# A change to a kernel

A Trainium2 kernel in raw Bass. Each change is traced through the code before it is run; then its result is given, and at the end why.

## The inputs

The reference program's inputs, by name, type and shape:

~~~text
L0_attn_x: float32 [4, 2048, 256]
L0_attn_rkv_w: float32 [1536, 256]
L0_attn_out_w: float32 [256, 512]
L0_attn_time_decay: float32 [256]
L0_attn_time_first: float32 [256]
L0_attn_time_decay_rev: float32 [256]
L0_attn_time_first_rev: float32 [256]
L0_ffn_gate_w: float32 [32, 256]
L0_ffn_gate_b: float32 [32]
L0_ffn_w1: float32 [32, 257, 1024]
L0_ffn_w2: float32 [32, 1025, 256]
L1_attn_wq: float32 [256, 256]
L1_attn_wk: float32 [256, 256]
L1_attn_wv: float32 [256, 256]
L1_ffn_router_prob: float32 [4, 512, 4]
L1_ffn_norm_w: float32 [256]
L1_ffn_norm_b: float32 [256]
L1_ffn_q_w: float32 [256, 256]
L1_ffn_q_b: float32 [256]
L1_ffn_k_w: float32 [256, 256]
L1_ffn_k_b: float32 [256]
L1_ffn_v_w: float32 [256, 256]
L1_ffn_v_b: float32 [256]
L1_ffn_o_w: float32 [256, 256]
L1_ffn_o_b: float32 [256]
~~~

## The kernel

This version passes the check below. Parts that the changes do not touch are left out, as marked.

~~~python
from contextlib import ExitStack
import concourse.bass as bass
from concourse import mybir
F32 = mybir.dt.float32
F32R = mybir.dt.float32r
ALU = mybir.AluOpType
ACT = mybir.ActivationFunctionType
AX_X = mybir.AxisListType.X
P = 128
B, T, D = 4, 2048, 256
TOK = B * T
GT = 512
J = GT // P
NG = TOK // GT
CC = D // P
EPS = 1e-5
def wait(eng, sem, value, step=None):
    if isinstance(value, int):
        if value > 0:
            eng.wait_ge(sem, value)
        return
    eng.wait_ge(sem, value)
    if step is not None:
        eng.sem_inc(step, 1)
# ... lines 25 to 37 left out
    def __init__(self, eng, sem, per_round, step=None):
        self.eng, self.sem, self.per, self.step = eng, sem, per_round, step
# ... lines 40 to 48 left out
    def link(self, ins, apart=False):
# ... lines 50 to 53 left out
class Mem:
    def __init__(self, nc, ctx, tag):
        self.nc, self.ctx, self.tag, self.sems = nc, ctx, tag, []
        ctx.callback(self.clear)
    def clear(self):
        self.nc.clear_and_free_semaphores(self.sems)
        self.nc.all_engine_barrier()
    def sb(self, name, shape, dt=F32):
        return self.ctx.enter_context(self.nc.sbuf_tensor(f"{self.tag}_{name}", shape, dt))
    def ps(self, name, shape, dt=F32):
        return self.ctx.enter_context(self.nc.psum_tensor(f"{self.tag}_{name}", shape, dt))
    def sem(self, name):
        self.sems.append(self.nc.alloc_semaphore(name=f"{self.tag}_{name}"))
        return self.sems[-1]
def group(v, g):
    if isinstance(g, int):
        return v[g]
    n = len(v.shape)
    axes = " ".join("abcdef"[:n - 1])
    return v[bass.ds(g, 1)].rearrange(f"o {axes} -> (o a) {' '.join('abcdef'[1:n - 1])}")
def tokens(ap):
    return ap.rearrange("(g j p) n -> g p j n", j=J, p=P)
# ... lines 76 to 78 left out
        ins = nc.vector.bn_stats(stats[:, j, :], src[:, j, :])
    ch.link(ins, apart=True)
    for j in range(J):
        ins = nc.vector.bn_aggr(mv[:, j, :], stats[:, j, :])
# ... lines 83 to 88 left out
        ins = nc.vector.tensor_scalar(dst[:, j, :], src[:, j, :], mv[:, j, 0:1], rstd[:, j:j + 1],
                                      ALU.subtract, ALU.mult)
# ... lines 91 to 94 left out
        X = [m.sb(f"X{u}", [P, J, D]) for u in range(2)]
        XN = [m.sb(f"XN{u}", [P, J, D]) for u in range(2)]
        XT = [m.sb(f"XT{u}", [P, CC, GT]) for u in range(2)]
# ... lines 98 to 101 left out
        nhalf = m.sb("nhalf", [P, J])
        ident = m.sb("ident", [P, P])
        PT = [m.ps(f"PT{u}", [P, CC, GT]) for u in range(2)]
        loaded = [m.sem(f"loaded{u}") for u in range(2)]
        stored = [m.sem(f"stored{u}") for u in range(2)]
        const_ld, half_set, var_ready, rstd_ready, xn_ready = (m.sem(n) for n in (
            "const_ld", "half_set", "var_ready", "rstd_ready", "xn_ready"))
        turned, evac, dve_chain, pool_chain, dve_step, pool_step = (m.sem(n) for n in (
            "turned", "evac", "dve_chain", "pool_chain", "dve_step", "pool_step"))
        out_v = xnT_d.rearrange("c p (g t) -> g p c t", t=GT)
        block = ctx.enter_context(nc.Block())
        R = NG // 2
        @block.sync
        def _(sp):
            sp.dma_start(ident[:, :], ident_d).then_inc(const_ld, 16)
            def body(i):
                for u in range(2):
                    wait(sp, xn_ready, 2 * i + u - 1)
                    sp.dma_start(X[u][:, :, :], group(x_v, 2 * i + u)).then_inc(loaded[u], 16)
            peeled(sp, R, body)
# ... lines 122 to 174 left out
def phase_attention(nc, tag, H, DH, scale, qk_d, v_d, out_d, ident_d):
    N = B * H
    NBLK = T // P
    W = 512
# ... lines 179 to 182 left out
    VW = 32
# ... lines 184 to 255 left out
        ident = m.sb("ident", [P, P])
# ... lines 257 to 270 left out
        const_ld, preset, ring_put, ring_got, nm_ready, nmr_split, nmr_ready, mrow = (m.sem(n) for n in (
            "const_ld", "preset", "ring_put", "ring_got", "nm_ready", "nmr_split", "nmr_ready", "mrow"))
# ... lines 273 to 280 left out
        block = ctx.enter_context(nc.Block())
# ... lines 282 to 317 left out
            def store(it, s):
                wait(sp, norm_done, it + 1, sp_step)
                if TWO:
                    sp.dma_start(group(out_d, it), O[s % 2][:, :, :]).then_inc(ostored[s % 2], 16)
                    return
                for c in range(NCH):
                    sp.dma_start(group(out_d, it)[:, c * W:(c + 1) * W],
                                 O[s % 2][c * DH:(c + 1) * DH, :]).then_inc(ostored[s % 2], 16)
# ... lines 326 to 591 left out
def phase_wkv(nc, xnT_d, wT_d, decay_d, first_d, ident_d, ycat_d):
    TC = 1024
# ... lines 594 to 601 left out
        XT = [m.sb(f"XT{u}", [P, CC, T]) for u in range(2)]
# ... lines 603 to 606 left out
        ident = m.sb("ident", [P, P])
        PQ = [m.ps(f"PQ{q}", [P, TC]) for q in range(3)]
        NP = m.ps("NP", [P, TC])
        const_ld, w_exp, w_ready, proj, v_got, r_got, mscan, dd, relu, ex = (m.sem(n) for n in (
            "const_ld", "w_exp", "w_ready", "proj", "v_got", "r_got", "mscan", "dd", "relu", "ex"))
# ... lines 612 to 614 left out
        stored, x_ld = ([m.sem(f"{q}{u}") for u in range(2)] for q in ("stored", "x_ld"))
        x_v = xnT_d.rearrange("c p (b t) -> b p c t", t=T)
        y_v = ycat_d.rearrange("q p (b t) -> b q p t", t=T)
        block = ctx.enter_context(nc.Block())
# ... lines 619 to 637 left out
            def load(b):
                sp.dma_start(XT[b % 2][:, :, :], x_v[b]).then_inc(x_ld[b % 2], 16)
            def store(b, n):
                dr, h, c = UNITS[n]
                wait(sp, y_done, NU * b + n + 1)
                sp.dma_start(y_v[b][dr * CC + h, :, span(dr, c):span(dr, c) + TC],
                             Y[n % 2][:, :]).then_inc(stored[n % 2], 16)
# ... lines 645 to 732 left out
        def _(pool):
            for g in range(B * NU):
                s = g % 2
                wait(pool, p_done, g - 1)
                wait(pool, v_got, g + 1)
                wait(pool, carry, 3 * g + 2)
                wait(pool, ex, 4 * g + 2)
                nc.gpsimd.tensor_tensor(EV[s][:, :], E2S[s][:, :], V[s][:, :], ALU.mult).then_inc(pv, 1)
                wait(pool, n_put, g - 1)
                wait(pool, ex, 4 * g + 3)
                nc.gpsimd.tensor_tensor(T2[s][:, :], E2[s][:, :], V[s][:, :], ALU.mult).then_inc(pv, 1)
# ... lines 744 to 829 left out
EXPERTS = 32
HEADS1, DH1 = 16, 16
HEADS2, DH2 = 8, 32
def phase_rows(nc, tag, src_kind, src, x_d, xnew_d, ident_d, post_kind, post, xn_d=None):
    E4 = T // GT
    NL = 3 if post_kind == "sliced" else 2
    H, DH = (HEADS1, DH1) if post_kind == "rope" else (HEADS2, DH2)
    with ExitStack() as ctx:
        m = Mem(nc, ctx, tag)
        X = [m.sb(f"X{u}", [P, J, D]) for u in range(2)]
        XN = [m.sb(f"XN{u}", [P, J, D]) for u in range(2)]
        TMP = m.sb("TMP", [P, J, D])
        XT = [m.sb(f"XT{u}", [P, CC, GT]) for u in range(2)]
        stats, mv, veps, rstd = ([m.sb(f"{q}{k}", [P, J] + e) for k in range(NL)]
                                 for q, e in (("stats", [6]), ("mv", [2]), ("veps", []), ("rstd", [])))
        nhalf = m.sb("nhalf", [P, J])
        ident = m.sb("ident", [P, P])
        PT = m.ps("PT", [P, CC, GT])
        if src_kind != "heads":
            PA = m.ps("PA", [P, J, D])
# ... lines 850 to 862 left out
        else:
            VW = 32
            WQ = m.sb("WQ", [P, CC, 3 * D])
            HI = [m.sb(f"HI{u}", [P, 4, GT], F32R) for u in range(2)]
            LO = [m.sb(f"LO{u}", [P, 4, GT], F32R) for u in range(2)]
            VB = [m.sb(f"VB{u}", [P, H, J, VW]) for u in range(2)]
        if post_kind == "rope":
            ROPE = m.sb("ROPE", [P, T // P, 2, 2, DH // 2])
            RT = [m.sb(f"RT{k}", [P, 2, H, DH // 2]) for k in range(4)]
            QR = [m.sb(f"QR{u}", [P, J, 2, H, DH]) for u in range(2)]
            QF = [m.sb(f"QF{u}", [P, GT]) for u in range(2)]
            QK = [m.ps(f"QK{u}", [P, 2 * D]) for u in range(2)]
            PV = m.ps("PV", [P, 2, D])
            PQ = m.ps("PQ", [P, GT])
        if post_kind == "sliced":
# ... lines 878 to 882 left out
            PV = m.ps("PV", [P, J, D])
# ... lines 884 to 889 left out
        a_ld, x_ld, x_st, n_st, l_st = ([m.sem(f"{n}{u}") for u in range(2)]
# ... lines 891 to 896 left out
        block = ctx.enter_context(nc.Block())
        def a_tile(u, j):
            return PA[:, j, :] if src_kind != "heads" else A[u][:, :, j, :]
        def before(b, e, k=1):
# ... lines 901 to 906 left out
        def _(sp):
# ... lines 908 to 925 left out
            def load(b, e):
# ... lines 927 to 942 left out
            def store(b, e):
                g, u = E4 * b + e, e % 2
                wait(sp, xnew, g + 1, sstep)
                sp.dma_start(group(tokens(xnew_d), g), X[u][:, :, :]).then_inc(x_st[u], 16)
                if xn_d is not None:
                    wait(sp, xn_ready, g + 1, sstep)
                    sp.dma_start(group(tokens(xn_d), g), XN[u][:, :, :]).then_inc(n_st[u], 16)
            def store_post(b, e):
# ... lines 951 to 955 left out
                else:
                    wait(sp, split_done, 4 * g + 4, sstep)
                    qk = group(post[-2].rearrange("a l (b h) d t -> b a l (h d) t", b=B), b)
# ... lines 959 to 983 left out
        def _(pool):
# ... lines 985 to 1002 left out
            def split(b, e, ks):
                g, u = E4 * b + e, e % 2
                for k in ks:
                    if k == 0:
                        wait(pool, l_st[u], stored_by(b, e), pstep)
                    wait(pool, qk_got, 4 * g + k + 1, pstep)
                    nc.gpsimd.tensor_copy(HI[u][:, k, :], QF[k % 2][:, :]).then_inc(hi_done, 1)
                    wait(pool, hi_done, 4 * g + k + 1)
                    nc.gpsimd.tensor_tensor(LO[u][:, k, :], QF[k % 2][:, :], HI[u][:, k, :].bitcast(F32),
                                            ALU.subtract).then_inc(split_done, 1)
# ... lines 1013 to 1027 left out
        def _(pe):
            pe.wait_ge(const_ld, 16 * NCONST)
            def source(b, e):
# ... lines 1031 to 1044 left out
            def turn(b, e):
                g, u = E4 * b + e, e % 2
                S = XI if post_kind == "sliced" else XN
                wait(pe, inner, g + 1)
                wait(pe, xt, g)
                for c in range(CC):
                    for j in range(J):
                        ins = nc.tensor.transpose(PT[:, c, j * P:(j + 1) * P],
                                                  S[u][:, j, c * P:(c + 1) * P], ident[:, :])
                ins.then_inc(turned, 1)
            def project(b, e):
# ... lines 1056 to 1099 left out
            def turn_qk(b, e, k):
                g, u = E4 * b + e, e % 2
                a, c = divmod(k, CC)
                if k == 0:
                    wait(pe, post_done, J * (g + 1), pe_step)
                wait(pe, qk_got, 4 * g + k, pe_step)
                hs = slice(c * (H // CC), (c + 1) * (H // CC))
                for j in range(J):
                    ins = nc.tensor.transpose(PQ[:, j * P:(j + 1) * P], QR[u][:, j, a, hs, :], ident[:, :])
                ins.then_inc(qk_put, 1)
# ... lines 1110 to 1124 left out
        def _(act):
            act.wait_ge(const_ld, 16 * NCONST)
            def copy_turned(b, e):
                g, u = E4 * b + e, e % 2
                wait(act, turned, g + 1)
                if post_kind == "gate":
                    wait(act, proj, g - 1)
                else:
                    wait(act, vproj, V_PARTS * (g - 1))
                nc.scalar.activation(XT[u][:, :, :], PT[:, :, :], ACT.Copy).then_inc(xt, 1)
# ... lines 1135 to 1159 left out
            def take_qk(b, e, k):
                g = E4 * b + e
                wait(act, qk_put, 4 * g + k + 1)
                wait(act, split_done, 4 * g + k - 1)
                nc.scalar.activation(QF[k % 2][:, :], PQ[:, :], ACT.Copy).then_inc(qk_got, 1)
# ... lines 1165 to 1177 left out
        def _(dve):
# ... lines 1179 to 1198 left out
            def post_rope(b, e, js):
                g, u = E4 * b + e, e % 2
                for j in js:
                    blk = J * e + j
                    qk = QK[j % 2][:, :].rearrange("p (a h i r) -> p a h i r", a=2, h=H, r=2)
# ... lines 1204 to 1277 left out
def phase_sliced(nc, ao_d, x_d, xnew_d, xl_d, ident_d, w_d, bias_d, nw_d, nb_d, qk_d, v_d):
    E4 = T // GT
    NGR = B * E4
    H, DH = HEADS2, DH2
    NX = 3
    tag = "r6"
    with ExitStack() as ctx:
        m = Mem(nc, ctx, tag)
        A = [m.sb(f"A{u}", [P, HEADS1, J, DH1]) for u in range(NX)]
        X = [m.sb(f"X{u}", [P, J, D]) for u in range(NX)]
        XS, XN, XI = ([m.sb(f"{q}{u}", [P, J, D]) for u in range(2)] for q in ("XS", "XN", "XI"))
        XT = [m.sb(f"XT{u}", [P, CC, GT]) for u in range(2)]
        ST0, ST1 = (m.sb(q, [P, J, 6]) for q in ("ST0", "ST1"))
        MV0, MV1 = (m.sb(q, [P, J, 2]) for q in ("MV0", "MV1"))
        VE0, RS0 = (m.sb(q, [P, J]) for q in ("VE0", "RS0"))
        VE1 = m.sb("VE1", [P, 2, J])
        RS1 = [m.sb(f"RS1{u}", [P, 2, J]) for u in range(2)]
        NB0, NB1 = ([m.sb(f"{q}{u}", [P, J]) for u in range(2)] for q in ("NB0", "NB1"))
        nhalf = m.sb("nhalf", [P, 2, J])
        ident = m.sb("ident", [P, P])
        WQ, WS = (m.sb(q, [P, CC, 3 * D]) for q in ("WQ", "WS"))
# ... lines 1299 to 1304 left out
        HI = [m.sb(f"HI{u}", [P, 4, GT], F32R) for u in range(2)]
        LO = [m.sb(f"LO{u}", [P, 4, GT], F32R) for u in range(2)]
        VB = [m.sb(f"VB{u}", [P, H, J, DH]) for u in range(2)]
        PT = m.ps("PT", [P, CC, GT])
        PO = [m.ps(f"PO{a}", [P, CC, GT]) for a in range(2)]
        PV = m.ps("PV", [P, J, D])
        const_ld, half_set, stat0, stat1, var0, var1, eps0, eps1, rs0, rs1 = (m.sem(n) for n in (
            "const_ld", "half_set", "stat0", "stat1", "var0", "var1", "eps0", "eps1", "rs0", "rs1"))
        nb0_done, nb1_done, x_sum, xs_done, xn_done, xi_done, turned, xt, proj, vproj = (m.sem(n) for n in (
            "nb0_done", "nb1_done", "x_sum", "xs_done", "xn_done", "xi_done", "turned", "xt", "proj", "vproj"))
        hi_done, lo_done, v_done, nb_wide, w_scaled, b_put, b_done = (m.sem(n) for n in (
            "hi_done", "lo_done", "v_done", "nb_wide", "w_scaled", "b_put", "b_done"))
        a_ld, x_ld = ([m.sem(f"{n}{u}") for u in range(NX)] for n in ("a_ld", "x_ld"))
        xs_st, xn_st, l_st = ([m.sem(f"{n}{u}") for u in range(2)] for n in ("xs_st", "xn_st", "l_st"))
        block = ctx.enter_context(nc.Block())
# ... lines 1320 to 1322 left out
        def _(sp):
            def load(g):
                b, e = divmod(g, E4)
                u = g % NX
                ab = ao_d.rearrange("(b h) p n d -> b p h n d", b=B)[b]
                wait(sp, x_sum, g - NX + 1)
                sp.dma_start(A[u][:, :, :, :], ab[:, :, e * J:(e + 1) * J, :]).then_inc(a_ld[u], 16)
                wait(sp, xi_done, g - NX + 1)
                wait(sp, xs_done, g - NX + 1)
                wait(sp, xn_done, g - NX + 1)
                sp.dma_start(X[u][:, :, :], group(tokens(x_d), g)).then_inc(x_ld[u], 16)
            def store(g):
                u = g % 2
                wait(sp, xs_done, g + 1)
                sp.dma_start(group(tokens(xnew_d), g), XS[u][:, :, :]).then_inc(xs_st[u], 16)
                wait(sp, xn_done, g + 1)
                sp.dma_start(group(tokens(xl_d), g), XN[u][:, :, :]).then_inc(xn_st[u], 16)
            def store_qkv(g):
                b, e = divmod(g, E4)
                u = g % 2
                qk = qk_d.rearrange("a l (b h) d t -> b a l (h d) t", b=B)[b]
# ... lines 1344 to 1373 left out
        def _(pool):
            nc.gpsimd.memset(nhalf[:, :, :], -0.5).then_inc(half_set, 1)
            pool.wait_ge(half_set, 1)
            def scale0(g):
                wait(pool, var0, g + 1)
                nc.gpsimd.tensor_scalar(VE0[:, :], MV0[:, :, 1], EPS, None, ALU.add).then_inc(eps0, 1)
                wait(pool, eps0, g + 1)
                nc.gpsimd.tensor_tensor(RS0[:, :], VE0[:, :], nhalf[:, 0, :], ALU.pow).then_inc(rs0, 1)
            def scale1(g):
                wait(pool, var1, g + 1)
                nc.gpsimd.tensor_scalar(VE1[:, 0, :], MV1[:, :, 1], 1.0 + EPS, EPS * EPS, ALU.mult,
                                        ALU.add).then_inc(eps1, 1)
                nc.gpsimd.tensor_scalar(VE1[:, 1, :], MV1[:, :, 1], EPS, None, ALU.add).then_inc(eps1, 1)
                wait(pool, xn_done, g - 1)
                wait(pool, eps1, 2 * g + 2)
                nc.gpsimd.tensor_tensor(RS1[g % 2][:, :, :], VE1[:, :, :], nhalf[:, :, :], ALU.pow).then_inc(rs1, 1)
# ... lines 1390 to 1395 left out
        def _(pe):
# ... lines 1397 to 1409 left out
            def turn(g):
                wait(pe, xi_done, g + 1)
                wait(pe, xt, g)
                for c in range(CC):
                    for j in range(J):
                        ins = nc.tensor.transpose(PT[:, c, j * P:(j + 1) * P],
                                                  XI[g % 2][:, j, c * P:(c + 1) * P], ident[:, :])
                ins.then_inc(turned, 1)
            def project(g):
# ... lines 1419 to 1442 left out
        def _(act):
# ... lines 1444 to 1460 left out
            def copy_turned(g):
                wait(act, turned, g + 1)
                wait(act, vproj, g - 1)
                nc.scalar.activation(XT[g % 2][:, :, :], PT[:, :, :], ACT.Copy).then_inc(xt, 1)
            def high(g):
                e, u = g % E4, g % 2
                wait(act, l_st[u], 80 * (g // 2))
                for a in range(2):
                    wait(act, proj, 2 * g + a + 1)
                    for c in range(CC):
                        q = a * CC + c
                        nc.scalar.activation(HI[u][:, q, :], PO[a][:, c, :], ACT.Identity,
                                             bias=BCE[:, e, q:q + 1]).then_inc(hi_done, 1)
# ... lines 1474 to 1480 left out
        def _(dve):
            def stats_a(g):
                wait(dve, a_ld[g % NX], 16 * (g // NX + 1))
                for j in range(J):
                    ins = nc.vector.bn_stats(ST0[:, j, :], A[g % NX][:, :, j, :])
                ins.then_inc(stat0, 1)
                wait(dve, stat0, g + 1)
                for j in range(J):
                    ins = nc.vector.bn_aggr(MV0[:, j, :], ST0[:, j, :])
                ins.then_inc(var0, 1)
            def add(g):
                u = g % NX
                wait(dve, rs0, g + 1)
                wait(dve, x_ld[u], 16 * (g // NX + 1))
# ... lines 1495 to 1498 left out
                ins.then_inc(x_sum, 1)
                wait(dve, xs_done, g - 1)
                nc.vector.scalar_tensor_tensor(out=NB0[g % 2][:, :], in0=MV0[:, :, 0], scalar=-1.0, in1=RS0[:, :],
                                               op0=ALU.mult, op1=ALU.mult).then_inc(nb0_done, 1)
            def stats_x(g):
                wait(dve, x_sum, g + 1)
                for j in range(J):
                    ins = nc.vector.bn_stats(ST1[:, j, :], X[g % NX][:, j, :])
                ins.then_inc(stat1, 1)
                wait(dve, stat1, g + 1)
                for j in range(J):
                    ins = nc.vector.bn_aggr(MV1[:, j, :], ST1[:, j, :])
                ins.then_inc(var1, 1)
            def inner(g):
                u = g % 2
                wait(dve, rs1, g + 1)
                wait(dve, turned, g - 1)
                for j in range(J):
                    ins = nc.vector.tensor_scalar(XI[u][:, j, :], X[g % NX][:, j, :], MV1[:, j, 0:1],
                                                  RS1[u][:, 0, j:j + 1], ALU.subtract, ALU.mult)
                ins.then_inc(xi_done, 1)
                wait(dve, xn_done, g - 1)
                nc.vector.scalar_tensor_tensor(out=NB1[u][:, :], in0=MV1[:, :, 0], scalar=-1.0, in1=RS1[u][:, 1, :],
                                               op0=ALU.mult, op1=ALU.mult).then_inc(nb1_done, 1)
            def low(g):
                e, u = g % E4, g % 2
                wait(dve, l_st[u], 80 * (g // 2))
                for q in range(2 * CC):
                    a, c = divmod(q, CC)
                    wait(dve, hi_done, 4 * g + q + 1)
                    nc.vector.scalar_tensor_tensor(out=LO[u][:, q, :], in0=PO[a][:, c, :], scalar=BCE[:, e, q:q + 1],
                                                   in1=HI[u][:, q, :].bitcast(F32), op0=ALU.add,
                                                   op1=ALU.subtract).then_inc(lo_done, 1)
            def values(g):
                e, u = g % E4, g % 2
                wait(dve, vproj, g + 1)
                bv = BVE[:, e, :].rearrange("p (h d) -> p h d", d=DH).unsqueeze(2).to_broadcast([P, H, J, DH])
                nc.vector.tensor_tensor(VB[u][:, :, :, :], PV[:, :, :].rearrange("p j (h d) -> p h j d", d=DH),
                                        bv, ALU.add).then_inc(v_done, 1)
            stats_a(0)
            dve.wait_ge(const_ld, 16 * 6)
            for c in range(CC):
                nc.vector.tensor_copy(NBB[:, c, :], NB[:, c:c + 1].to_broadcast([P, P])).then_inc(nb_wide, 1)
            for c in range(CC):
                nc.vector.tensor_scalar(WS[:, c, :], WQ[:, c, :], NW[:, c:c + 1], None, ALU.mult).then_inc(w_scaled, 1)
            for g in range(NGR):
                add(g)
                stats_x(g)
                if g + 1 < NGR:
                    stats_a(g + 1)
                inner(g)
                if g == 0:
                    dve.wait_ge(b_put, 1)
                    nc.vector.tensor_tensor(BCE[:, :, :],
                                            PO[0][:, 0, 0:E4 * 2 * CC].rearrange("p (e q) -> p e q", q=2 * CC),
                                            BC[:, :].unsqueeze(1).to_broadcast([P, E4, 2 * CC]),
                                            ALU.add).then_inc(b_done, 1)
                    nc.vector.tensor_tensor(BVE[:, :, :], PV[:, :, :],
                                            BV[:, :].unsqueeze(1).to_broadcast([P, E4, D]), ALU.add).then_inc(b_done, 1)
                    dve.wait_ge(b_done, 2)
                else:
                    low(g - 1)
# ... lines 1561 to 1566 stand in the diff
    NE = EXPERTS
    EG = NE // 4
    BE = B * NE
    with ExitStack() as ctx:
        m = Mem(nc, ctx, "moe")
        LG = m.sb("LG", [BE, T])
        TOP = m.sb("TOP", [BE, 8])
        RP = m.sb("RP", [BE, T])
        nmax, total, rtotal = (m.sb(n, [BE, 1]) for n in ("nmax", "total", "rtotal"))
        WTS = m.sb("WTS", [P, NB, BE])
        XB = [m.sb(f"XB{u}", [P, NB, D]) for u in range(2)]
        MTS = m.sb("MTS", [P, CC, NE, B])
        ME = m.sb("ME", [P, CC, 4, B])
        PICK = m.sb("PICK", [NE, NE, B])
        PK = m.sb("PK", [NE, 4, B])
        W1 = [m.sb(f"W1{u}", [P, 4, CC, HID]) for u in range(2)]
        W2 = [m.sb(f"W2{u}", [P, 4, HC, D]) for u in range(2)]
        B1 = m.sb("B1", [NE, HID])
        B2 = m.sb("B2", [NE, D])
        HS = m.sb("HS", [P, HID])
        HT = m.sb("HT", [P, HC, 4, B])
        OS = m.sb("OS", [P, EG, D])
        ident = m.sb("ident", [P, P])
        PH = m.ps("PH", [P, HID])
        TP = m.ps("TP", [P, HC, P])
        PM = m.ps("PM", [P, 512])
        PO = m.ps("PO", [P, 512])
# ... lines 1594 to 1596 left out
        (const_ld, lg_ld, nmax_done, zeroed, exp_done, soft, w_done, w_st, wt_put,
         wt_got, mts_done, me_done, h_put, h_got, t_put, t_got, o_put,
         o_got, o_st, xb_used, sp_step, dve_step, pe_step, act_step) = (m.sem(n) for n in names)
        w1_ld, w2_ld, x_ld = ([m.sem(f"{n}{u}") for u in range(2)] for n in ("w1_ld", "w2_ld", "x_ld"))
# ... lines 1601 to 1603 left out
        block = ctx.enter_context(nc.Block())
        def part(v, eg, k):
# ... lines 1606 to 1609 left out
        def _(sp):
            sp.dma_start(LG[:, :], lg_d.rearrange("b e t -> (b e) t")).then_inc(lg_ld, 16)
            for b in range(2):
                sp.dma_start(XB[b][:, :, :], xb_v[b]).then_inc(x_ld[b], 16)
            for dst, ap in ((ident[:, :], ident_d), (PICK[:, :, :], pick_d), (B1[:, :], w1_d[:, D, :]),
                            (B2[:, :], w2_d[:, HID, :])):
                sp.dma_start(dst, ap).then_inc(const_ld, 16)
            def load(eg, u):
                wait(sp, h_put, eg - 1, sp_step)
                for k in range(4):
                    sp.dma_start(W1[u][:, k, :, :], part(w1_v, eg, k)).then_inc(w1_ld[u], 16)
                wait(sp, o_put, eg - 1, sp_step)
                for k in range(4):
                    sp.dma_start(W2[u][:, k, :, :], part(w2_v, eg, k)).then_inc(w2_ld[u], 16)
            for eg in range(2):
                load(eg, eg)
            for b in range(2, B):
                sp.wait_ge(xb_used, b - 1)
                sp.dma_start(XB[b % 2][:, :, :], xb_v[b]).then_inc(x_ld[b % 2], 16)
            sp.wait_ge(w_done, 1)
            sp.dma_start(w_d.rearrange("b e t -> (b e) t"), LG[:, :]).then_inc(w_st, 16)
# ... lines 1631 to 1640 left out
        def _(dve):
# ... lines 1642 to 1647 left out
            nc.vector.tensor_scalar(LG[:, :], LG[:, :], rtotal[:, 0:1], None, ALU.mult).then_inc(soft, 1)
# ... lines 1649 to 1681 left out
        def _(act):
# ... lines 1683 to 1694 left out
        def _(pe):
# ... lines 1696 to 1743 left out
def phase_out(nc, ao_d, ow_d, ob_d, xl_d, x_d, out_d):
    E4 = T // GT
    with ExitStack() as ctx:
        m = Mem(nc, ctx, "fin")
        AT = [m.sb(f"AT{u}", [P, CC, GT]) for u in range(2)]
        X = [m.sb(f"X{u}", [P, J, D]) for u in range(2)]
# ... lines 1750 to 1755 left out
        nhalf = m.sb("nhalf", [P, J])
        PA = m.ps("PA", [P, J, D])
# ... lines 1758 to 1761 left out
        a_ld, x_ld, z_ld, x_st = ([m.sem(f"{n}{u}") for u in range(2)] for n in ("a_ld", "x_ld", "z_ld", "x_st"))
        block = ctx.enter_context(nc.Block())
# ... lines 1764 to 1766 left out
        def _(sp):
# ... lines 1768 to 1770 left out
            def load(b, e):
                g, u = E4 * b + e, e % 2
                ab = group(ao_d.rearrange("(b c h) d t -> b (h d) c t", b=B, c=CC), b)
                wait(sp, a_done, g - 1, sstep)
                sp.dma_start(AT[u][:, :, :], ab[:, :, e * GT:(e + 1) * GT]).then_inc(a_ld[u], 16)
                wait(sp, xnew, g - 1, sstep)
                sp.dma_start(Z[u][:, :, :], group(tokens(xl_d), g)).then_inc(z_ld[u], 16)
                wait(sp, x_st[u], nth(b, e) - 16, sstep)
                sp.dma_start(X[u][:, :, :], group(tokens(x_d), g)).then_inc(x_ld[u], 16)
# ... lines 1780 to 1783 left out
            for u in range(2):
                sp.wait_ge(x_st[u], 8 * B * E4)
        @block.tensor
        def _(pe):
            pe.wait_ge(const_ld, 32)
            def body(b):
                for e in range(E4):
                    g, u, mm = E4 * b + e, e % 2, D >> e
                    chunks = [(c, min(P, mm - c * P)) for c in range(CC) if mm > c * P]
                    wait(pe, a_ld[u], nth(b, e), pe_step)
# ... lines 1794 to 1798 left out
                    ins.then_inc(a_done, 1)
            peeled(pe, B, body)
        @block.scalar
        def _(act):
# ... lines 1803 to 1807 left out
            def store(g, u):
                wait(act, xnew, g + 1)
                act.dma_start(group(tokens(out_d), g), X[u][:, :, :]).then_inc(x_st[u], 16)
# ... lines 1811 to 1813 left out
        def _(pool):
            nc.gpsimd.memset(nhalf[:, :], -0.5).then_inc(half_set, 1)
            pool.wait_ge(half_set, 1)
            def body(b):
                for e in range(E4):
                    g = E4 * b + e
                    wait(pool, var, g + 1, pstep)
                    nc.gpsimd.tensor_scalar(veps[:, :], mv[:, :, 1], EPS, None, ALU.add).then_inc(pool_chain, 1)
                    wait(pool, pool_chain, g + 1)
                    nc.gpsimd.tensor_tensor(rstd[:, :], veps[:, :], nhalf[:, :], ALU.pow).then_inc(rs, 1)
            peeled(pool, B, body)
        @block.vector
        def _(dve):
            ch = Chain(dve, chain, 3 * E4, step)
            dve.wait_ge(const_ld, 32)
            def body(b):
                ch.start(b)
                for e in range(E4):
                    g, u, mm = E4 * b + e, e % 2, D >> e
                    wait(dve, z_ld[u], nth(b, e))
                    ch.link(nc.vector.tensor_tensor(Z[u][:, :, 0:mm], Z[u][:, :, 0:mm],
                                                    OB[:, 0:mm].unsqueeze(1).to_broadcast([P, J, mm]), ALU.add))
                    wait(dve, a_done, g + 1)
                    nc.vector.tensor_tensor(Z[u][:, :, 0:mm], Z[u][:, :, 0:mm], PA[:, :, 0:mm],
                                            ALU.add).then_inc(summed, 1)
# ... lines 1839 to 1842 left out
                    wait(dve, x_ld[u], nth(b, e))
                    nc.vector.tensor_tensor(X[u][:, :, :], X[u][:, :, :], TMP[:, :, :], ALU.add).then_inc(xnew, 1)
                ch.end()
            peeled(dve, B, body)
def sandwich(nc, d, out_d):
    def dram(name, shape):
        return nc.dram_tensor(name, shape, F32, kind="Internal").ap()
    xnT = dram("xnT", [CC, P, TOK])
    ycat = dram("ycat", [2 * CC, P, TOK])
    x1, xn2, x2, x3, xl = (dram(n, [TOK, D]) for n in ("x1", "xn2", "x2", "x3", "xl"))
    logits, routed = (dram(n, [B, EXPERTS, T]) for n in ("logits", "routed"))
    expert_out = dram("expert_out", [B, EXPERTS, D])
    qk1 = dram("qk1", [2, 2, B * HEADS1, DH1, T])
    v1 = dram("v1", [B * HEADS1, P, T // P, 32])
    ao1 = dram("ao1", [B * HEADS1, P, T // P, DH1])
    qk2 = dram("qk2", [2, 2, B * HEADS2, DH2, T])
    v2 = dram("v2", [B * HEADS2, P, T // P, 32])
    ao2 = dram("ao2", [B * HEADS2, DH2, T])
    ident = d["ident"]
    phase_norm_x(nc, tokens(d["x"]), ident, xnT)
    phase_wkv(nc, xnT, d["rkv_w"], d["decay"], d["first"], ident, ycat)
# ... lines 1864 to 1871 stand in the diff
def kernel(**inputs):
    import numpy as _np
    import concourse.bacc as _bacc
    from concourse.bass_utils import run_bass_kernel_spmd as _run
    a = {k: _np.asarray(v) for k, v in inputs.items()}
    def columns(name):
        return _np.stack([a[name], a[name + "_rev"]]).reshape(2 * CC, P).T
    def selector(dh):
        width = 32 if dh + 1 <= 32 else 64
        return (_np.arange(P)[:, None] % width == _np.arange(dh + 1)[None, :]).astype(_np.float32)
    freq = (1.0 / 10000.0 ** (_np.arange(0, DH1, 2, dtype=_np.float32) / DH1)).astype(_np.float32)
    angle = _np.outer(_np.arange(T, dtype=_np.float32), freq)
    rope = _np.stack([_np.cos(angle), _np.sin(angle)], 1)
    rope = _np.stack([rope * DH1 ** -0.5, rope], 2).reshape(T // P, P, 2, 2, DH1 // 2)
    arrays = {
        "x": a["L0_attn_x"].reshape(TOK, D),
        "rkv_w": a["L0_attn_rkv_w"].T,
        "decay": columns("L0_attn_time_decay"),
        "first": columns("L0_attn_time_first"),
        "out_w": a["L0_attn_out_w"].T,
        "gate_w": a["L0_ffn_gate_w"].T,
        "gate_b": a["L0_ffn_gate_b"].reshape(EXPERTS, 1),
        "w1": a["L0_ffn_w1"],
        "w2": a["L0_ffn_w2"],
        "wqkv1": _np.concatenate([a["L1_attn_wq"].T, a["L1_attn_wk"].T, a["L1_attn_wv"].T], 1),
        "wqkv2": _np.concatenate([a["L1_ffn_q_w"].T, a["L1_ffn_k_w"].T, a["L1_ffn_v_w"].T], 1),
# ... lines 1898 to 1900 left out
        "o_w": a["L1_ffn_o_w"].T,
        "o_b": a["L1_ffn_o_b"],
        "ident": _np.eye(P, dtype=_np.float32),
        "pick": _np.repeat(_np.eye(EXPERTS, dtype=_np.float32)[:, :, None], B, axis=2),
        "rope": rope.transpose(1, 0, 2, 3, 4).astype(_np.float32),
        "sel1": selector(DH1),
# ... lines 1907 to 1913 left out
    out_d = nc.dram_tensor("out_0", (TOK, D), F32, kind="ExternalOutput").ap()
    sandwich(nc, views, out_d)
    result = _run(nc, [feed], core_ids=[0]).results[0]["out_0"]
    return result.reshape(B, T, D)
~~~

## The check

Each version is built for the chip and then run in the instruction-level simulator with its race detector on. The run must end, and the outputs must be finite and agree with the reference within bounds. A version can fail by a data race, a semaphore race, a deadlock, NaN or inf, wrong values, a read of memory that it has not written, or a refusal by the build. The simulator fills memory that was never written with NaN and refuses most reads of bytes that still belong to an earlier tile. The race detector takes semaphore waits and drains, with what follows from them, as order. Queue order serves between TensorE's matmuls and transposes, except in the row-tile case below; on another engine it does not order a compute instruction's write after an earlier compute instruction's read, whatever the distance. It also counts as data races, when nothing orders them, two engines on one PSUM bank and 32-partition quadrant, reads included; two matmuls from different row tiles of one tiling mode into one bank and quadrant; and two Pool instructions in which different Q7 cores both read or both write the same 16 partitions, the cores being counted from each operand's start partition. A wait on an engine's compute instruction covers its earlier compute instructions. Most reads of SBUF or PSUM bytes last written under another tensor's name are refused, padding included.

## Change 1, to the kernel above

~~~diff
--- before.py
+++ after.py
@@ -1561,6 +1561,336 @@
                     values(g - 1)
             low(NGR - 1)
             values(NGR - 1)
+def phase_rope(nc, routed_d, eo_d, x_d, xnew_d, ident_d, w_d, rope_d, qk_d, v_d):
+    E4 = T // GT
+    NGR = B * E4
+    H, DH = HEADS1, DH1
+    VW = 32
+    NX = 3
+    NBK = T // P
+    tag = "r4"
+    with ExitStack() as ctx:
+        m = Mem(nc, ctx, tag)
+        A = [m.sb(f"A{u}", [EXPERTS, GT]) for u in range(NX)]
+        X = [m.sb(f"X{u}", [P, J, D]) for u in range(NX)]
+        XT = [m.sb(f"XT{u}", [P, CC, GT]) for u in range(2)]
+        O, OC = (m.sb(q, [EXPERTS, B, D]) for q in ("O", "OC"))
+        OST = m.sb("OST", [EXPERTS, B, 6])
+        OMV = m.sb("OMV", [EXPERTS, B, 2])
+        ST0, ST1 = (m.sb(q, [P, J, 6]) for q in ("ST0", "ST1"))
+        MV0, MV1 = (m.sb(q, [P, J, 2]) for q in ("MV0", "MV1"))
+        VE0, VE1, RS0 = (m.sb(q, [P, J]) for q in ("VE0", "VE1", "RS0"))
+        RS1 = [m.sb(f"RS1{u}", [P, J]) for u in range(2)]
+        nhalf = m.sb("nhalf", [P, J])
+        ident = m.sb("ident", [P, P])
+        MEAN = m.sb("MEAN", [P, P])
+        WQ, WC = (m.sb(q, [P, CC, 3 * D]) for q in ("WQ", "WC"))
+        ROPE = m.sb("ROPE", [P, NBK, 2, 2, DH // 2])
+        COS, SIN = (m.sb(q, [P, NBK, DH // 2, 2]) for q in ("COS", "SIN"))
+        TS = [m.sb(f"TS{u}", [P, 2 * D]) for u in range(2)]
+        QR = [m.sb(f"QR{u}", [P, J, 2 * D]) for u in range(2)]
+        QF = [m.sb(f"QF{u}", [P, GT]) for u in range(2)]
+        HI = [m.sb(f"HI{u}", [P, 4, GT], F32R) for u in range(2)]
+        LO = [m.sb(f"LO{u}", [P, 4, GT], F32R) for u in range(2)]
+        VB = [m.sb(f"VB{u}", [P, H, J, VW]) for u in range(2)]
+        PA = m.ps("PA", [P, J, D])
+        PT = m.ps("PT", [P, CC, GT])
+        QK = [m.ps(f"QK{u}", [P, 2 * D]) for u in range(2)]
+        PV = m.ps("PV", [P, 2, D])
+        PQ = m.ps("PQ", [P, GT])
+        const_ld, w_ld, o_ld, half_set, mean_set, vb_set, o_stat, o_var, o_cent, w_mean, w_cent, tables = (
+            m.sem(n) for n in ("const_ld", "w_ld", "o_ld", "half_set", "mean_set", "vb_set", "o_stat", "o_var",
+                               "o_cent", "w_mean", "w_cent", "tables"))
+        a_done, stat0, stat1, var0, var1, eps0, eps1, rs0, rs1, x_sum, turned, xt, half_turned = (m.sem(n) for n in (
+            "a_done", "stat0", "stat1", "var0", "var1", "eps0", "eps1", "rs0", "rs1", "x_sum", "turned", "xt",
+            "half_turned"))
+        proj, vproj, crossed, direct, roped, v_done, qk_put, qk_got, hi_done, split_done = (m.sem(n) for n in (
+            "proj", "vproj", "crossed", "direct", "roped", "v_done", "qk_put", "qk_got", "hi_done", "split_done"))
+        a_ld, x_ld, x_st = ([m.sem(f"{n}{u}") for u in range(NX)] for n in ("a_ld", "x_ld", "x_st"))
+        l_st = [m.sem(f"l_st{u}") for u in range(2)]
+        block = ctx.enter_context(nc.Block())
+        @block.sync
+        def _(sp):
+            def load(g):
+                b, e = divmod(g, E4)
+                u = g % NX
+                wait(sp, a_done, g - NX + 1)
+                sp.dma_start(A[u][:, :], routed_d[b][:, e * GT:(e + 1) * GT]).then_inc(a_ld[u], 16)
+                wait(sp, turned, g - NX + 1)
+                wait(sp, x_st[u], 16 * (g // NX))
+                sp.dma_start(X[u][:, :, :], group(tokens(x_d), g)).then_inc(x_ld[u], 16)
+            def store(g):
+                wait(sp, x_sum, g + 1)
+                sp.dma_start(group(tokens(xnew_d), g), X[g % NX][:, :, :]).then_inc(x_st[g % NX], 16)
+            def store_qkv(g):
+                b, e = divmod(g, E4)
+                u = g % 2
+                wait(sp, v_done, 2 * g + 2)
+                out = v_d.rearrange("(b h) p n w -> b p h n w", b=B)[b]
+                sp.dma_start(out[:, :, e * J:(e + 1) * J, :], VB[u][:, :, :, :]).then_inc(l_st[u], 16)
+                qk = qk_d.rearrange("a l (b h) d t -> b a l (h d) t", b=B)[b]
+                for a in range(2):
+                    wait(sp, split_done, 4 * g + 2 * a + 2)
+                    for part, tile in enumerate((HI, LO)):
+                        out = qk[a, part].rearrange("(c p) t -> p c t", p=P)
+                        sp.dma_start(out[:, :, e * GT:(e + 1) * GT],
+                                     tile[u][:, 2 * a:2 * a + 2, :].bitcast(F32)).then_inc(l_st[u], 16)
+            sp.dma_start(O[:, :, :], eo_d.rearrange("b e d -> e b d")).then_inc(o_ld, 16)
+            load(0)
+            sp.dma_start(WQ[:, :, :], w_d.rearrange("(c p) n -> p c n", p=P)).then_inc(w_ld, 16)
+            sp.dma_start(ident[:, :], ident_d).then_inc(const_ld, 16)
+            sp.dma_start(ROPE[:, :, :, :, :], rope_d).then_inc(const_ld, 16)
+            load(1)
+            for g in range(NGR):
+                if g + 2 < NGR:
+                    load(g + 2)
+                store(g)
+                if g > 1:
+                    store_qkv(g - 2)
+            store_qkv(NGR - 2)
+            store_qkv(NGR - 1)
+            for u in range(NX):
+                sp.wait_ge(x_st[u], 16 * len(range(u, NGR, NX)))
+            for u in range(2):
+                sp.wait_ge(l_st[u], 40 * NGR)
+        @block.gpsimd
+        def _(pool):
+            nc.gpsimd.memset(nhalf[:, :], -0.5).then_inc(half_set, 1)
+            nc.gpsimd.memset(MEAN[:, :], 1.0 / D).then_inc(mean_set, 1)
+            for u in range(2):
+                ins = nc.gpsimd.memset(VB[u][:, :, :, :], 0.0)
+            ins.then_inc(vb_set, 1)
+            pool.wait_ge(vb_set, 1)
+            for u in range(2):
+                ins = nc.gpsimd.memset(VB[u][:, :, :, DH:DH + 1], 1.0)
+            ins.then_inc(vb_set, 1)
+            pool.wait_ge(half_set, 1)
+            def scale0(g):
+                wait(pool, var0, g + 1)
+                nc.gpsimd.tensor_scalar(VE0[:, :], MV0[:, :, 1], EPS, None, ALU.add).then_inc(eps0, 1)
+                wait(pool, eps0, g + 1)
+                nc.gpsimd.tensor_tensor(RS0[:, :], VE0[:, :], nhalf[:, :], ALU.pow).then_inc(rs0, 1)
+            def scale1(g):
+                wait(pool, var1, g + 1)
+                nc.gpsimd.tensor_scalar(VE1[:, :], MV1[:, :, 1], EPS, None, ALU.add).then_inc(eps1, 1)
+                wait(pool, roped, J * (g - 1))
+                wait(pool, v_done, 2 * (g - 1))
+                wait(pool, eps1, g + 1)
+                nc.gpsimd.tensor_tensor(RS1[g % 2][:, :], VE1[:, :], nhalf[:, :], ALU.pow).then_inc(rs1, 1)
+            def split(g, k):
+                u = g % 2
+                if k == 0:
+                    wait(pool, l_st[u], 80 * (g // 2))
+                wait(pool, qk_got, 4 * g + k + 1)
+                nc.gpsimd.tensor_copy(HI[u][:, k, :], QF[k % 2][:, :]).then_inc(hi_done, 1)
+                wait(pool, hi_done, 4 * g + k + 1)
+                nc.gpsimd.tensor_tensor(LO[u][:, k, :], QF[k % 2][:, :], HI[u][:, k, :].bitcast(F32),
+                                        ALU.subtract).then_inc(split_done, 1)
+            scale0(0)
+            scale1(0)
+            for g in range(NGR):
+                if g + 1 < NGR:
+                    scale0(g + 1)
+                if g > 0:
+                    split(g - 1, 0)
+                    split(g - 1, 1)
+                if g + 1 < NGR:
+                    scale1(g + 1)
+                if g > 0:
+                    split(g - 1, 2)
+                    split(g - 1, 3)
+            for k in range(4):
+                split(NGR - 1, k)
+        @block.tensor
+        def _(pe):
+            def source(g):
+                u = g % NX
+                wait(pe, a_ld[u], 16 * (g // NX + 1))
+                wait(pe, x_sum, g)
+                for j in range(J):
+                    ins = nc.tensor.matmul(PA[:, j, :], A[u][:, j * P:(j + 1) * P], OC[:, g // E4, :],
+                                           start=True, stop=True)
+                ins.then_inc(a_done, 1)
+            def turn(g):
+                wait(pe, x_sum, g + 1)
+                for c in range(CC):
+                    wait(pe, xt, CC * (g - 1) + c + 1)
+                    for j in range(J):
+                        ins = nc.tensor.transpose(PT[:, c, j * P:(j + 1) * P],
+                                                  X[g % NX][:, j, c * P:(c + 1) * P], ident[:, :])
+                    if c < CC - 1:
+                        ins.then_inc(half_turned, 1)
+                ins.then_inc(turned, 1)
+            def project(g, j):
+                u = g % 2
+                wait(pe, xt, CC * (g + 1))
+                wait(pe, roped, J * g + j - 1)
+                for c in range(CC):
+                    ins = nc.tensor.matmul(QK[j % 2][:, :], XT[u][:, c, j * P:(j + 1) * P], WC[:, c, 0:2 * D],
+                                           start=(c == 0), stop=(c == CC - 1))
+                ins.then_inc(proj, 1)
+            def project_v(g, q):
+                u = g % 2
+                wait(pe, v_done, 2 * g + q)
+                for jj in range(2):
+                    j = 2 * q + jj
+                    for c in range(CC):
+                        ins = nc.tensor.matmul(PV[:, jj, :], XT[u][:, c, j * P:(j + 1) * P], WC[:, c, 2 * D:3 * D],
+                                               start=(c == 0), stop=(c == CC - 1))
+                ins.then_inc(vproj, 1)
+            def turn_qk(g, k):
+                u = g % 2
+                if k == 0:
+                    wait(pe, roped, J * (g + 1))
+                wait(pe, qk_got, 4 * g + k)
+                for j in range(J):
+                    ins = nc.tensor.transpose(PQ[:, j * P:(j + 1) * P], QR[u][:, j, k * P:(k + 1) * P], ident[:, :])
+                ins.then_inc(qk_put, 1)
+            pe.wait_ge(o_cent, 1)
+            source(0)
+            pe.wait_ge(mean_set, 1)
+            pe.wait_ge(w_ld, 16)
+            for c in range(CC):
+                nc.tensor.matmul(QK[0][:, :], MEAN[:, :], WQ[:, c, 0:2 * D], start=(c == 0), stop=(c == CC - 1))
+            for c in range(CC):
+                ins = nc.tensor.matmul(PV[:, 0, :], MEAN[:, :], WQ[:, c, 2 * D:3 * D],
+                                       start=(c == 0), stop=(c == CC - 1))
+            ins.then_inc(w_mean, 1)
+            pe.wait_ge(const_ld, 32)
+            for g in range(NGR):
+                turn(g)
+                if g > 0:
+                    turn_qk(g - 1, 0)
+                if g + 1 < NGR:
+                    source(g + 1)
+                if g == 0:
+                    pe.wait_ge(w_cent, 2 * CC)
+                for j in range(J):
+                    project(g, j)
+                    if j % 2:
+                        project_v(g, j // 2)
+                    if g > 0 and j < J - 1:
+                        turn_qk(g - 1, j + 1)
+            for k in range(4):
+                turn_qk(NGR - 1, k)
+        @block.scalar
+        def _(act):
+            def copy_turned(g):
+                for c in range(CC):
+                    if c < CC - 1:
+                        wait(act, half_turned, g + 1)
+                    else:
+                        wait(act, turned, g + 1)
+                    wait(act, vproj, 2 * (g - 1))
+                    nc.scalar.activation(XT[g % 2][:, c, :], PT[:, c, :], ACT.Copy).then_inc(xt, 1)
+            def take_qk(g, k):
+                wait(act, qk_put, 4 * g + k + 1)
+                wait(act, split_done, 4 * g + k - 1)
+                nc.scalar.activation(QF[k % 2][:, :], PQ[:, :], ACT.Copy).then_inc(qk_got, 1)
+            def values(g, q):
+                u = g % 2
+                wait(act, vproj, 2 * g + q + 1)
+                wait(act, rs1, g + 1)
+                wait(act, l_st[u], 80 * (g // 2))
+                for jj in range(2):
+                    j = 2 * q + jj
+                    ins = nc.scalar.activation(VB[u][:, :, j, 0:DH], PV[:, jj, :].rearrange("p (h d) -> p h d", d=DH),
+                                               ACT.Identity, scale=RS1[u][:, j:j + 1])
+                ins.then_inc(v_done, 1)
+            act.wait_ge(vb_set, 2)
+            for g in range(NGR):
+                copy_turned(g)
+                if g > 0:
+                    take_qk(g - 1, 0)
+                    take_qk(g - 1, 1)
+                values(g, 0)
+                if g > 0:
+                    take_qk(g - 1, 2)
+                    take_qk(g - 1, 3)
+                values(g, 1)
+            for k in range(4):
+                take_qk(NGR - 1, k)
+        @block.vector
+        def _(dve):
+            def stats_a(g):
+                wait(dve, a_done, g + 1)
+                for j in range(J):
+                    ins = nc.vector.bn_stats(ST0[:, j, :], PA[:, j, :])
+                ins.then_inc(stat0, 1)
+                wait(dve, stat0, g + 1)
+                for j in range(J):
+                    ins = nc.vector.bn_aggr(MV0[:, j, :], ST0[:, j, :])
+                ins.then_inc(var0, 1)
+            def add(g):
+                u = g % NX
+                wait(dve, rs0, g + 1)
+                wait(dve, x_ld[u], 16 * (g // NX + 1))
+                for j in range(J):
+                    ins = nc.vector.scalar_tensor_tensor(out=X[u][:, j, :], in0=PA[:, j, :], scalar=RS0[:, j:j + 1],
+                                                         in1=X[u][:, j, :], op0=ALU.mult, op1=ALU.add)
+                ins.then_inc(x_sum, 1)
+            def stats_x(g):
+                wait(dve, x_sum, g + 1)
+                for j in range(J):
+                    ins = nc.vector.bn_stats(ST1[:, j, :], X[g % NX][:, j, :])
+                ins.then_inc(stat1, 1)
+                wait(dve, stat1, g + 1)
+                for j in range(J):
+                    ins = nc.vector.bn_aggr(MV1[:, j, :], ST1[:, j, :])
+                ins.then_inc(var1, 1)
+            def rope(g, j):
+                u, blk, n = g % 2, J * (g % E4) + j, J * g + j
+                heads = [t[:, :].rearrange("p (h i r) -> p h i r", i=DH // 2, r=2) for t in (QK[j % 2], TS[j % 2])]
+                qk, ts = heads
+                cos, sin = (t[:, blk, :, :].unsqueeze(1).to_broadcast([P, 2 * H, DH // 2, 2]) for t in (COS, SIN))
+                wait(dve, proj, n + 1)
+                wait(dve, rs1, g + 1)
+                nc.vector.scalar_tensor_tensor(out=ts, in0=qk[:, :, :, ::-1], scalar=RS1[u][:, j:j + 1], in1=sin,
+                                               op0=ALU.mult, op1=ALU.mult).then_inc(crossed, 1)
+                nc.vector.scalar_tensor_tensor(out=qk, in0=qk, scalar=RS1[u][:, j:j + 1], in1=cos,
+                                               op0=ALU.mult, op1=ALU.mult).then_inc(direct, 1)
+                if j == 0:
+                    wait(dve, qk_put, 4 * (g - 1))
+                wait(dve, crossed, n + 1)
+                wait(dve, direct, n + 1)
+                nc.vector.tensor_tensor(QR[u][:, j, :], QK[j % 2][:, :], TS[j % 2][:, :], ALU.add).then_inc(roped, 1)
+            dve.wait_ge(o_ld, 16)
+            for b in range(B):
+                ins = nc.vector.bn_stats(OST[:, b, :], O[:, b, :])
+            ins.then_inc(o_stat, 1)
+            dve.wait_ge(o_stat, 1)
+            for b in range(B):
+                ins = nc.vector.bn_aggr(OMV[:, b, :], OST[:, b, :])
+            ins.then_inc(o_var, 1)
+            dve.wait_ge(o_var, 1)
+            for b in range(B):
+                ins = nc.vector.tensor_scalar(OC[:, b, :], O[:, b, :], OMV[:, b, 0:1], None, ALU.subtract)
+            ins.then_inc(o_cent, 1)
+            stats_a(0)
+            add(0)
+            stats_x(0)
+            dve.wait_ge(w_mean, 1)
+            for c in range(CC):
+                nc.vector.tensor_tensor(WC[:, c, 0:2 * D], WQ[:, c, 0:2 * D], QK[0][:, :],
+                                        ALU.subtract).then_inc(w_cent, 1)
+                nc.vector.tensor_tensor(WC[:, c, 2 * D:3 * D], WQ[:, c, 2 * D:3 * D], PV[:, 0, :],
+                                        ALU.subtract).then_inc(w_cent, 1)
+            dve.wait_ge(const_ld, 32)
+            for r in range(2):
+                nc.vector.tensor_copy(COS[:, :, :, r], ROPE[:, :, 0, 1, :]).then_inc(tables, 1)
+                nc.vector.tensor_scalar(SIN[:, :, :, r], ROPE[:, :, 1, 1, :], 2.0 * r - 1.0, None,
+                                        ALU.mult).then_inc(tables, 1)
+            dve.wait_ge(tables, 4)
+            for g in range(NGR):
+                if g + 1 < NGR:
+                    stats_a(g + 1)
+                rope(g, 0)
+                rope(g, 1)
+                if g + 1 < NGR:
+                    add(g + 1)
+                    stats_x(g + 1)
+                rope(g, 2)
+                rope(g, 3)
 def phase_experts(nc, lg_d, xn_d, w1_d, w2_d, pick_d, ident_d, w_d, o_d):
     HID = 1024
     NB, HC = T // P, HID // P
@@ -1864,8 +2194,8 @@
     phase_rows(nc, "r2", "scan", (ycat, d["out_w"]), d["x"], x1, ident,
                "gate", (d["gate_w"], d["gate_b"], logits), xn_d=xn2)
     phase_experts(nc, logits, xn2, d["w1"], d["w2"], d["pick"], ident, routed, expert_out)
-    phase_rows(nc, "r4", "experts", (routed, expert_out), x1, x2, ident, "rope", (d["wqkv1"], d["rope"], qk1, v1))
-    phase_attention(nc, "at1", HEADS1, DH1, 1.0, qk1, v1, ao1, ident)
+    phase_rope(nc, routed, expert_out, x1, x2, ident, d["wqkv1"], d["rope"], qk1, v1)
+    phase_attention(nc, "at1", HEADS1, DH1, DH1 ** -0.5, qk1, v1, ao1, ident)
     phase_sliced(nc, ao1, x2, x3, xl, ident, d["wqkv2"], d["bias2"], d["norm_w"], d["norm_b"], qk2, v2)
     phase_attention(nc, "at2", HEADS2, DH2, D ** -0.5, qk2, v2, ao2, ident)
     phase_out(nc, ao2, d["o_w"], d["o_b"], xl, x3, out_d)
~~~

### Trace

1. Hunk walk.
 - Hunk 1 adds `phase_rope`. SBUF: triple slots `A`, `X`; double slots `XT`, `RS1`, `TS`, `QR`, `QF`, `HI`, `LO`, `VB`; single tiles `O`, `OC`, `OST`, `OMV`, `ST0/1`, `MV0/1`, `VE0/1`, `RS0`, `nhalf`, `ident`, `WQ`, `WC`, `ROPE`, `COS`, `SIN`, `MEAN`. PSUM: `PA`, `PT`, `QK[0..1]`, `PV`, `PQ`. It has its own semaphores and five engine streams over `NGR` = 16 groups.
 - Hunk 2 replaces the "experts"/"rope" `phase_rows` call by `phase_rope` and passes `DH1 ** -0.5` to the first attention.

2. Space. PSUM holds `PA` 4 KiB (2 banks), `PT` 2 banks, `QK` 2, `PV` 1, `PQ` 1, which makes exactly 8. The large SBUF tiles (`X` 12 KiB, `XT` 8, `O`/`OC` 8, the two weights 12, `QR` 16, `HI` 16, `LO` 16, `VB` 16, `A` 6, smaller ones) come to about 125 KiB, far under the limit.

3. Does centring keep the values? `MEAN` is 1/256, and the matmul over both `c` gives the column mean of `WQ` in every partition. `WC = WQ - mean`, so raw `X` times `WC` equals the centred product, and `RS1` is applied afterwards. `OC` likewise centres the expert rows. `rope` reads index 1 of the table, which is unscaled, and the attention scale supplies `DH1 ** -0.5`. The sine sign is -1 for r=0 and +1 for r=1, against the swapped pair. The arithmetic agrees.

4. First writes. `MEAN` is covered by `mean_set`, `WQ` by `w_ld`, `WC` by `w_cent` at 4 (2 per `c`), and `VB` padding by `vb_set` at 2. `COS` and `SIN` are covered by `tables` at 4. No read comes before its writer.

5. `PT` and `PV` banks. `turn(g)` writes bank c after `xt` reaches `2(g-1)+c+1`, so ACT has finished that bank. For g=1, c=0 the wait is 1, and c=1 waits 2. `project_v(g,q)` waits `v_done` 2g+q, so ACT's last read is done. The set-up read of `PV` and `QK[0]` by VectorE is closed by `pe.wait_ge(w_cent, 2 * CC)`. `PA` is refilled only after `x_sum` g, and the earlier `stats_a` reads are covered by that later VectorE instruction.

6. Now the two rotary instructions at n=0 (g=0, j=0). VectorE waits `proj` 1 and `rs1` 1. Then `out=ts, in0=qk[:, :, :, ::-1]` reads all of `QK[0]` and increments `crossed`. The next instruction is `out=qk, in0=qk`, writing all of `QK[0]`. Is there a wait between them? The waits `wait(dve, crossed, n + 1)` and `wait(dve, direct, n + 1)` both stand after the second instruction. So a VectorE write follows a VectorE read of the same PSUM bytes with nothing but queue order between them.

7. Does queue order serve there? The check's statement is plain: on an engine other than TensorE it does not order a write after an earlier read, whatever the distance. The Trainium skill's Vector engine page likewise warns that the DRAIN between two such instructions is not a data-visibility fence. Nothing else lies between: `proj` and `rs1` were met before the read. The same pair occurs for n=1 on `QK[1]`, for a middle n=33, and for n=63. This is an unordered read and write on every schedule.

8. Is the in-place form of the second instruction itself a fault? Its input and output are the same access pattern element for element, with one PSUM tensor input and `cos` in SBUF, and four-byte output. The operand form is legal.

9. `X` slots. `load(3)` waits `a_done` 1, `turned` 1 and `x_st[0]` 16, then overwrites `X[0]`. Who reads `X[0]` in group 0? `add(0)`, `turn(0)`, the store, and `stats_x(0)` through `bn_stats(ST1[:, j, :], X[g % NX][:, j, :])`. Does any of the three waits follow `stats_x(0)`? `turn(0)` waits only `x_sum` 1, which `add(0)` raises before `stats_x(0)`. The store waits `x_sum` 1 too. `a_done` 1 comes from `source(0)`, earlier still. `pe.wait_ge(w_cent, 2 * CC)` would carry it, but PE meets it after `turn(0)`.

10. So the DMA into `X[0]` is not ordered after `stats_x(0)`. A middle trip is the same: `load(6)` needs `turned` 4, `x_st[0]` 32 and `a_done` 4, and `turn(3)` depends on `x_sum` 4, while `stats_x(3)` comes after that `x_sum`. The preceding `store_qkv(1)` waits concern group 1. The last, `load(15)`, needs `turned` 13 and shows the same gap. The distance in time is large, so values are likely intact, but no semaphore path exists.

11. Other reuse. `TS[j%2]` is rewritten after `proj` n+1, which followed `roped` n-1, so the reader two steps back is finished. `QR` waits `qk_put` 4(g-1), which covers group g-2. `XT` waits `vproj` 2(g-1), and the last `project_v` follows all projections of that group on PE. `HI`/`LO` and `VB` wait `l_st` 80(g//2), from five DMAs of 16 per group. `ST1` and `MV1` are closed by the `rs1` wait in `rope`. These hold.

12. Deadlock. At g=1, PE does `turn(1)` after `x_sum` 2, which `add(1)` raises after `rope(0,1)`, needing only `proj` 2. `turn_qk(0,0)` needs `roped` 4, from `rope(0,3)`, with `proj` 4 already issued. ACT takes 0, 1, then `values(1,0)`, then 2, 3, matching PE's order of `turn_qk` and `project_v`. Pool's `scale1(2)` needs `stats_x(2)`, which needs `proj` 6, and PE reaches that without it. The final trips drain. No cycle appears.

13. Weighing. The build rules, space, initialisation and values hold. Two accesses lack order: the `QK` write after the `crossed` read, and the reload of `X` against `bn_stats`. Both are data races present on every schedule, and both lead to the same letter. The forecast is a race report, most likely on `QK` in `rope` or on the `X` slot at `load(3)`.

Verdict before the run: it fails with a data race (chance of passing: 5 in 100).

### Result

The version failed with a data race.

~~~text
RaceCondition: Single-core race (core 0)
WRITE(r4_X0) without proper synchronization with prior op READ(r4_X0) which is DVE instruction #1105, but this WRITE is only synchronized with DVE instructions through #1102. The current op is SDMA packets on HWDGE queue of SP (qSPDynamicHW) engines 0,1,2,3,4,5,6,7,8,9,10,11,12,13,14,15 (#231 on engine 0).
Prior Instruction I-7445 : DVE BNStats out=[dt.float32@r4_ST1_set+12:[[24, 128], [1, 6]]] in=[dt.float32@r4_X0_set+512:[[1024, 128], [1, 256]]] 
Current Instruction I-5280 :  SP DMACopy wait:S[r4_x_st0]>=16 out=[dt.float32@r4_X0_set:[[1024, 128], [256, 4], [1, 256]]] in=[dt.float32@x1_set+393216:[[256, 128], [32768, 4], [1, 256]]] queue=qSPDynamicHW mode=Copy oob_is_err=True cce_op=AluOpType.bypass single_packet=False ant_dge_precooked=True  update:S[r4_x_ld0]+=16
~~~

## Trying a fix

Step 9 found this fault: READ #1105 is `stats_x(0)` at j=2, #1102 is the last instruction of `add(0)`, and the WRITE, I-5280, is `load(3)`. The reload must wait on `stat1`. Step 6's separate `QK` race also needs its `crossed` wait moved.

~~~diff
--- before.py
+++ after.py
@@ -1618,4 +1618,5 @@
                 sp.dma_start(A[u][:, :], routed_d[b][:, e * GT:(e + 1) * GT]).then_inc(a_ld[u], 16)
                 wait(sp, turned, g - NX + 1)
+                wait(sp, stat1, g - NX + 1)
                 wait(sp, x_st[u], 16 * (g // NX))
                 sp.dma_start(X[u][:, :, :], group(tokens(x_d), g)).then_inc(x_ld[u], 16)
@@ -1848,9 +1849,9 @@
                 nc.vector.scalar_tensor_tensor(out=ts, in0=qk[:, :, :, ::-1], scalar=RS1[u][:, j:j + 1], in1=sin,
                                                op0=ALU.mult, op1=ALU.mult).then_inc(crossed, 1)
+                wait(dve, crossed, n + 1)
                 nc.vector.scalar_tensor_tensor(out=qk, in0=qk, scalar=RS1[u][:, j:j + 1], in1=cos,
                                                op0=ALU.mult, op1=ALU.mult).then_inc(direct, 1)
                 if j == 0:
                     wait(dve, qk_put, 4 * (g - 1))
-                wait(dve, crossed, n + 1)
                 wait(dve, direct, n + 1)
                 nc.vector.tensor_tensor(QR[u][:, j, :], QK[j % 2][:, :], TS[j % 2][:, :], ALU.add).then_inc(roped, 1)
~~~

`stat1` at g-2 covers every `bn_stats` through group g-3, so each reload of `X` follows its last reader. `stats_x` depends on no later load, so no cycle arises. The moved `crossed` wait orders the `QK` read before the in-place write. No storage is added. The main risk is a further fault in later groups that the early stop hid. Chance of passing: 82 in 100.

The patched version passed the check.

The pass confirms the cure for the `X` reload; it was not run on a chip. The wait is needed at `load(3)` and `load(4)` and redundant from `load(5)` on, where `store_qkv` already carries the order. No run tested the moved `crossed` wait alone, so the "`QK` race" rests on the check's stated rule, not on a message.

## Why change 1 failed

The check's rule decides the case: semaphore waits, with what follows from them, give order, and a signal on a compute instruction covers its own instruction, the earlier compute instructions on that engine and what their waits covered, but no later instruction. `x_sum` is raised ahead of the statistics, so a wait on it alone does not cover them. In `phase_sliced` the same read is protected: `load` waits for `xi_done`, raised by `inner`, which runs after `bn_stats` on VectorE.

A chip can be harmed at `X`: the Trainium skill's architecture page calls unsynced concurrent access to the same memory a real hazard. Whether the DMA would overtake the read was not run.

The trace in hindsight. Step 9 decided it, and its answer holds for `load(3)`.

Step 10 is false on its later trips. Before `load(6)`, `store_qkv(1)` waits for `split_done` 8, which `split(1, 3)` raises after Pool's `scale1(3)` has waited for `var1` 4, so `stats_x(3)` is covered. Before `load(15)`, `store_qkv(10)` covers `stats_x(12)` in the same way. Only `load(3)` and `load(4)` lack a path, since no `store_qkv` comes before them. Its "The distance in time is large" is a guess: the store and the statistics both become ready at `x_sum` of their group.

Step 12 is false in "needing only `proj` 2": `rope(0,1)` also waits for `rs1` 1, and `add(1)` for `rs0` 2 and `x_ld[1]` 16. Its conclusion stands.

In step 7, the DRAIN warning of the Trainium skill's Vector engine page concerns a read after a write; the pair on `QK` is a write after a read, so the check's rule alone carries that step.

To carry over. To carry over, when a rewrite reloads a slot, list every reader of it and check, for each compute reader, that some wait or drain before the reload follows its last read, directly or through a chain of waits on other engines. A semaphore raised by an earlier instruction, as `x_sum` before `bn_stats`, by itself covers nothing behind it.
